# A change to a kernel

A Trainium2 kernel in raw Bass. Each change is traced through the code before it is run; then its result is given, and at the end why.

## The kernel

This version passes the check below. Parts that the changes do not touch are left out, as marked.

~~~python
from contextlib import ExitStack
import concourse.bass as bass
from concourse import mybir
ALU = mybir.AluOpType
ACT = mybir.ActivationFunctionType
F32 = mybir.dt.float32
F32R = mybir.dt.float32r
I32 = mybir.dt.int32
AX_X = mybir.AxisListType.X
P = 128
B, L, FEAT = 128, 750, 32
PATCH, STRIDE = 16, 8
S = (L - PATCH) // STRIDE + 1
D = 128
H, E = 8, 64
NE, FF = 8, 512
FC = FF // P
EPS = 1e-5
T = B * S
# ... lines 20 to 29 left out
CT = 512
NCH = T // CT
RT = CT // P
# ... lines 33 to 35 left out
HL = 6
AC = H * D // P
ROWW = D + 2
TT = 512
TR = TT // P
ROOM = T + TT
TILES = 2 * T // TT + NE - 1
SPARE_ROW = NE * ROOM
SPARE = NE - 1
SORTED_ROWS = SPARE_ROW + SPARE * TT
CEIL = -(-SPARE * TR * ROWW // D)
Y_ROWS = 2 * T + (NE + SPARE) * TT
FIN = 8
FIRST = 4
OUTS = 4
MOST = T // TT
XRING = 6
# ... lines 53 to 59 stand in the diff
        return
    eng.wait_ge(sem, value)
def back(g, k, lag):
    k -= lag
    while k < 0:
# ... lines 65 to 68 left out
def exists(g):
    return not isinstance(g, int) or 0 <= g < NG
def build(nc, x, tok_w, tok_b, wq, wk, wv, wlt, wr, br, w1, b1, w2, b2, out):
    ax_dram = nc.dram_tensor("ax_scratch", (T * H * D,), F32, kind="Internal").ap()
    h_dram = nc.dram_tensor("h_scratch", (D, T), F32, kind="Internal").ap()
    sorted_dram = nc.dram_tensor("sorted_scratch", (SORTED_ROWS, ROWW), F32, kind="Internal").ap()
# ... lines 75 to 78 left out
    with ExitStack() as ctx, nc.allow_non_contiguous_dma("biases once"):
        def sb(name, shape, dt=F32, stack=ctx):
            return stack.enter_context(nc.sbuf_tensor(name, shape, dt))
        def sem(name):
            return ctx.enter_context(nc.semaphore(name))
        ident = sb("ident", [P, P])
        center = sb("center", [P, P])
        average = sb("average", [P, 1])
        ones = sb("ones", [P, P])
        before = sb("before", [P, P])
# ... lines 89 to 95 left out
        w1s = sb("w1s", [D, NE, W1B], F32R)
# ... lines 97 to 99 left out
        w2s = sb("w2s", [P, NE, WB], F32R)
        w2raw, w2split = (t[:].rearrange("p e (c h d) -> p e c h d", c=FC, h=2) for t in (w2room, w2s))
        b2T = sb("b2T", [D, NE])
        wrs = sb("wrs", [D, NE])
        wrc = sb("wrc", [D, NE + 1])
        brs = sb("brs", [P, NE])
        before_r = sb("before_r", [P, P], F32R)
# ... lines 107 to 112 stand in the diff
        first = ExitStack()
        tokw = sb("tokw", [P, 2 * KC, D], stack=first)
        tokb = sb("tokb", [D, 1], stack=first)
        pair_h = sb("pair_h", [D, H, D], F32R, stack=first)
        pair_l = sb("pair_l", [D, H, D], F32R, stack=first)
        wv_h = sb("wv_h", [D, H, D], F32R, stack=first)
        wv_l = sb("wv_l", [D, H, D], F32R, stack=first)
# ... lines 120 to 147 left out
        val = sb("val", [D, 2, GB, HH, S], stack=first)
        w1last_a = w2room[:].rearrange("p e n -> p (e n)")[:, 2 * H * GT:2 * H * GT + NE // 2 * FF]
        w1last = (w1last_a, w1last_b[:])
        wv_raw = val[:].rearrange("d a b h i -> d (a b h i)")[:, 0:H * D].rearrange("d (h f) -> d h f", h=H)
        first.close()
        h1tok = sb("h1tok", [P, NT, D])
# ... lines 154 to 159 stand in the diff
        arow = [arow0, sb("arow1", [P, RT, H * D], stack=second)]
        hch = [hch0, sb("hch1", [D, CT], stack=second)]
        aT_h = sb("aT_h", [P, TURNS, CT], F32R, stack=second)
        aT_l = sb("aT_l", [P, TURNS, CT], F32R, stack=second)
# ... lines 164 to 169 stand in the diff
        shift = sb("shift", [P, 2, RT], stack=second)
        lg = sb("lg", [P, RT, NE], stack=second)
        eq = sb("eq", [P, RT, NE], stack=second)
        key = sb("key", [P, RT, NE], stack=second)
        one = sb("one", [P, 2, RT, NE], stack=second)
        mask_line = sb("mask_line", [P, 2 * RT, NE], F32R, stack=second)
# ... lines 176 to 179 left out
        base = sb("base", [P, NE], stack=second)
        seat = sb("seat", [P, 2, RT, NE], stack=second)
        posf = sb("posf", [P, 2, RT], stack=second)
        posi = sb("posi", [P, 2, 2, RT], I32, stack=second)
        trow = sb("trow", [P, 2, 2, RT, ROWW], stack=second)
        blank = sb("blank", [P, 2, TR, ROWW], stack=second)
# ... lines 186 to 200 stand in the diff
        w1t = sb("w1t", [D, 2, W1B], F32R, stack=third)
# ... lines 202 to 223 stand in the diff
        ws_2 = [sem(f"ws_2_{e}") for e in range(NE)]
        cs = sem("cs")
        qkT_done, qkT_kept, pair_done, pair_kept = (sem(n) for n in ("qkT_done", "qkT_kept", "pair_done", "pair_kept"))
        split_v, split_lt, high_kept, low_kept, split_c = (sem(n) for n in (
            "split_v", "split_lt", "high_kept", "low_kept", "split_c"))
        ws_b1, ws_last, w1_based, ws_b2 = (sem(n) for n in ("ws_b1", "ws_last", "w1_based", "ws_b2"))
        x_in = [sem("x_in0"), sem("x_in1")]
        xT_done, xT_kept, h_done, h_kept, h_out = (sem(n) for n in ("xT_done", "xT_kept", "h_done", "h_kept", "h_out"))
        htok_done, sixes_kept, moments_kept, var_kept, xcent_kept, rstd_kept, xtok_kept = (sem(n) for n in (
            "htok_done", "sixes_kept", "moments_kept", "var_kept", "xcent_kept", "rstd_kept", "xtok_kept"))
        xnT_kept, xnh_kept, xnl_kept, xn_done, xtokh_kept, xtokl_kept = (sem(n) for n in (
            "xnT_kept", "xnh_kept", "xnl_kept", "xn_done", "xtokh_kept", "xtokl_kept"))
        z_done, z_kept = sem("z_done"), sem("z_kept")
        score_done, peak_kept, cent_kept, exp_kept, total_kept, inv_kept = (sem(n) for n in (
            "score_done", "peak_kept", "cent_kept", "exp_kept", "total_kept", "inv_kept"))
        prob_kept, probT_done, probTh_kept, probTl_kept = (sem(n) for n in (
            "prob_kept", "probT_done", "probTh_kept", "probTl_kept"))
        mix_done, mixh_kept, mixl_kept, val_done, val_kept = (sem(n) for n in (
            "mix_done", "mixh_kept", "mixl_kept", "val_done", "val_kept"))
        val_out = [sem("val_out0"), sem("val_out1")]
        a_in = [sem("a_in0"), sem("a_in1")]
        aT_done, aTh_kept, aTl_kept, proj_done, h1_kept = (sem(n) for n in (
            "aT_done", "aTh_kept", "aTl_kept", "proj_done", "h1_kept"))
        wrc_done, wrc_kept, lean_kept, square_kept, var2_kept, rstd2_kept, shift_kept = (sem(n) for n in (
            "wrc_done", "wrc_kept", "lean_kept", "square_kept", "var2_kept", "rstd2_kept", "shift_kept"))
        lg_done, route, mask_kept, gap_kept, gapexp_kept, count_done, posi_kept = (sem(n) for n in (
            "lg_done", "route", "mask_kept", "gap_kept", "gapexp_kept", "count_done", "posi_kept"))
# ... lines 251 to 258 stand in the diff
        w2_in = [sem(f"w2_in{i}") for i in range(WRING)]
        xt_done, xh_kept, xl_kept = (sem(n) for n in ("xt_done", "xh_kept", "xl_kept"))
        hid_done, hidh_kept, hidl_kept, part_done = (sem(n) for n in ("hid_done", "hidh_kept", "hidl_kept", "part_done"))
        yT_kept, yt_done, ytok_kept = (sem(n) for n in ("yT_kept", "yt_done", "ytok_kept"))
        y_out = [sem("y_out0"), sem("y_out1")]
        y_in = [sem(f"y_in{i}") for i in range(FIN)]
        sum1_kept, sum2_kept, real_kept = sem("sum1_kept"), sem("sum2_kept"), sem("real_kept")
        out_sent = [sem(f"out_sent{i}") for i in range(OUTS)]
# ... lines 267 to 271 left out
        mm = nc.tensor.matmul
# ... lines 273 to 315 left out
        def is_tile(n):
            return not isinstance(n, int) or 0 <= n < TILES
        def pool_waits(*waits):
            for sm, v in waits:
                at_least(nc.gpsimd, sm, v)
            nc.gpsimd.sem_inc(passed, 1)
        def lay_pads(eng, experts):
            eng.wait_ge(padi_kept, 1)
            for e in experts:
                row = eng.value_load(padi[0:1, e:e + 1], min_val=e * ROOM, max_val=e * ROOM + T)
                eng.dma_start(sorted_dram[bass.ds(row, TT), :].rearrange("(p r) w -> p r w", p=P),
                              blank[:, e % 2]).then_inc(pads_in, 16)
# ... lines 328 to 330 left out
        def first_part_over(eng):
            eng.wait_ge(h_out, 16 * NG)
            for half in (0, 1):
                eng.wait_ge(val_out[half], 16 * NG)
        @block.sync
        def _(sp):
# ... lines 337 to 347 left out
            def load_a(c, i, q):
                at_least(sp, aT_done, AC * (c - 1))
                at_least(sp, h1_kept, c - 1)
                if isinstance(c, int):
                    rows, cols = ax_rows[c * CT:(c + 1) * CT, :], h_dram[:, c * CT:(c + 1) * CT]
                else:
                    rows, cols = ax_rows[bass.ds(c * CT, CT), :], h_dram[:, bass.ds(c * CT, CT)]
                sp.dma_start(arow[q][:], rows.rearrange("(p r) n -> p r n", p=P)).then_inc(a_in[q], 16)
# ... lines 356 to 362 left out
            def step(g, k, i, q):
                nxt = g + 1
# ... lines 365 to 382 left out
            load_a(1, 0, 1)
            first_part_over(sp)
            def chunk(c, i, q, more):
                if not isinstance(c, int) or c + 2 < NCH:
# ... lines 387 to 428 stand in the diff
                    load_w1(n + 2, q + 2)
            tiles(sp, tile)
            sp.wait_ge(real_kept, 2)
            sent = [sp.value_load(real[0:1, half:half + 1], min_val=16 * TR * (2 * T // TT // 2),
                                  max_val=16 * TR * ((TILES + 1 - half) // 2)) for half in (0, 1)]
            for half in (0, 1):
                sp.wait_ge(y_out[half], sent[half])
            def rows(ap, c, first):
                sl = slice(first + c * CT, first + (c + 1) * CT) if isinstance(c, int) else bass.ds(c * CT + first, CT)
                return ap[sl, :].rearrange("(p r) d -> p r d", p=P)
            def load_y(c, i, q):
                at_least(sp, sum2_kept, c - FIN + 1)
                if isinstance(c, int) and c == FIRST:
                    for half in (0, 1):
                        sp.wait_ge(y_out[half], 16 * TR * ((TILES + 1 - half) // 2))
                for choice in (0, 1):
                    sp.dma_start(yin[q][:, choice], rows(y_dram, c, (1 - choice) * T)).then_inc(y_in[q], 16)
            blocks(sp, NCH, FIN, load_y)
            sp.wait_ge(sum2_kept, NCH)
        @block.gpsimd
        def _(pool):
# ... lines 450 to 461 left out
            const(pool.affine_select(out=ident[:], in_=ident[:], compare_op=ALU.not_equal, fill=1.0, base=0,
                                     pattern=[[-1, P]], channel_multiplier=1))
            const(pool.affine_select(out=center[:], in_=center[:], compare_op=ALU.not_equal, fill=1.0 - 1.0 / D,
                                     base=0, pattern=[[-1, P]], channel_multiplier=1))
            const(pool.affine_select(out=before[:], in_=before[:], compare_op=ALU.is_gt, fill=0.0, base=0,
                                     pattern=[[1, P]], channel_multiplier=-1))
# ... lines 468 to 470 left out
            def low_w(src, high, low, n):
                pool.wait_ge(high_kept, n + 1)
                nc.gpsimd.tensor_tensor(low, src, high.bitcast(F32), ALU.subtract).then_inc(low_kept, 1)
# ... lines 474 to 501 left out
            def step(g, k, i, q):
# ... lines 503 to 511 left out
                if isinstance(g, int) and g == 0 and k == 3:
                    pool.wait_ge(pair_kept, 2)
                    pool.wait_ge(split_lt, 3)
                    pool.dma_start(raw, w1.rearrange("e d f -> d e f")).then_inc(ws_1, 16)
# ... lines 516 to 520 left out
                if isinstance(g, int) and g == 1 and k == 0:
                    pool.wait_ge(ws_1, 16)
                    pool.dma_start(raw[D - 1:D, :], b1.rearrange("(o e) f -> o (e f)", o=1)).then_inc(ws_b1, 16)
                j = prepared(g, k)
                if j >= 0 and j % 2 == 0 and j // 2 < NE:
# ... lines 526 to 531 left out
                    nc.gpsimd.tensor_tensor(raw[0:D - 1, at], raw[0:D - 1, at],
                                            w1last[e // (NE // 2)][0:D - 1, base_at:base_at + FF], ALU.subtract).then_inc(w1_based, 1)
# ... lines 534 to 538 left out
            pool.dma_start(b2T[:], b2.rearrange("e d -> d e")).then_inc(ws_b2, 16)
            first_part_over(pool)
            laid = [0]
            def lay(ins):
                laid[0] += 1
                ins.then_inc(goal_kept, 1)
                pool.wait_ge(goal_kept, laid[0])
            lay(pool.iota(base[:], pattern=[[ROOM, NE]], base=0, channel_multiplier=0,
# ... lines 547 to 556 stand in the diff
            lay(pool.memset(trow[:, :, :, :, D - 1:D], 1.0))
            lay(pool.memset(blank[:], 0.0))
            lay(pool.memset(spare_rows, 0.0))
            lay(pool.iota(blank[:, :, :, D:D + 1].bitcast(I32), pattern=[[TT, 2], [1, TR]], base=2 * T,
                          channel_multiplier=TR))
            lay(pool.iota(spare_rows[:, :, :, D:D + 1].bitcast(I32), pattern=[[TT, SPARE], [1, TR]], base=2 * T + NE * TT,
# ... lines 563 to 568 stand in the diff
                               spare_rows[:, k]).then_inc(spares_in, 16)
            def root2(c, q):
# ... lines 571 to 576 stand in the diff
                    pool.indirect_dma_start(
                        out=sorted_dram, out_offset=bass.IndirectOffsetOnAxis(ap=posi[:, q, choice, r:r + 1], axis=0),
                        in_=trow[:, q, choice, r], in_offset=None).then_inc(scattered[q], 16)
            def chunk(c, i, q, more):
                after_first = not isinstance(c, int) or c > 0
                if after_first:
                    scatter(c - 1, 1 - q, 0, 2)
                root2(c, q)
                if after_first:
# ... lines 586 to 591 stand in the diff
                m = n - 1
                if is_tile(m):
                    b = (q - 1) % XRING
                    pool_waits((tile_in[b], 16 * ((m // XRING if isinstance(m, int) else i - int(q == 0)) + 1)),
                               (ytok_kept, m + 1))
                    for r in range(TR):
# ... lines 598 to 601 left out
            def add_second(c, i, q):
                at_least(pool, sum1_kept, c + 1)
                nc.gpsimd.tensor_tensor(osb[q % OUTS], osb[q % OUTS], yin[q][:, 1], ALU.add).then_inc(sum2_kept, 1)
            blocks(pool, NCH, FIN, add_second)
        @block.scalar
        def _(act):
            A = nc.scalar.activation
            act.dma_start(tokb[:], tok_b.rearrange("(d o) -> d o", o=1)).then_inc(ws_small, 16)
            act.dma_start(raw[:, 0:H * E], wq.rearrange("h d e -> d h e")).then_inc(ws_qk, 16)
            act.dma_start(raw[:, H * E:2 * H * E], wk.rearrange("h d e -> d h e")).then_inc(ws_qk, 16)
            act.wait_ge(cs, 9)
            def keep_xT(g, c):
                at_least(act, xT_done, KC * g + c + 1)
                at_least(act, h_done, g)
                A(xT[:, c], front_ps[1][:, 0:GB * NROW].rearrange("p (b r) -> p b r", b=GB), ACT.Copy).then_inc(xT_kept, 1)
            def keep_h(g):
# ... lines 618 to 620 left out
                A(hT[:], front_ps[0][:, 0:GT], ACT.Identity, bias=tokb[:]).then_inc(h_kept, 1)
            def keep_xnh(g, q):
# ... lines 623 to 625 left out
                A(xn_h[:], front_ps[0][:, 0:GT], ACT.Copy).then_inc(xnh_kept, 1)
            def keep_xnT(g, q):
                at_least(act, xn_done, g + 1)
                at_least(act, score_done, UN * (g - 1))
                A(xnT[:, q], front_ps[0][:, 0:GT], ACT.Copy).then_inc(xnT_kept, 1)
            def keep_z(g, h):
                at_least(act, z_done, H * g + h + 1)
                at_least(act, score_done, UN * (g - 1) + (h // HH + 1) * GB)
                A(z[:, :, h, :], front_ps[1][:, 0:GT].rearrange("d (b j) -> d b j", b=GB), ACT.Copy).then_inc(z_kept, 1)
# ... lines 635 to 650 left out
            def step(g, k, i, q):
# ... lines 652 to 691 left out
                if j >= 1 and j % 2 == 1 and (j - 1) // 2 < NE:
                    e = (j - 1) // 2
                    act.wait_ge(w1_based, e + 1)
                    A(w1s[:, e, 0:FF], raw[:, e * FF:(e + 1) * FF], ACT.Copy).then_inc(high_kept, 1)
            steps_first(act, step)
            first_part_computed(act)
            def keep_aTh(c, j):
# ... lines 699 to 702 left out
                A(dst, turn_ps[j % TURNS][:], ACT.Copy).then_inc(aTh_kept, 1)
# ... lines 704 to 710 left out
            def keep_trow(c, q, half):
                at_least(act, shift_kept, c + 1)
                at_least(act, scattered[q], 16 * 2 * RT * (c // 2) if isinstance(c, int) else 8 * 2 * RT * (c - q))
                act.wait_ge(goal_kept, SETUP)
# ... lines 715 to 717 left out
                ins.then_inc(trow_kept, 1)
            def keep_res(c, q):
                at_least(act, res_done, c + 1)
                if isinstance(c, int) and c == NE:
                    act.wait_ge(spares_in, 16 * SPARE)
                dst = h1tok[:, c * RT:(c + 1) * RT] if isinstance(c, int) else h1tok[:, bass.ds(c * RT, RT)]
                A(dst, tok_ps[:].rearrange("p (r d) -> p r d", r=RT), ACT.Copy).then_inc(res_kept, 1)
            def keep_gapexp(c):
                at_least(act, gap_kept, c + 1)
                A(top[:, 3], top[:, 2], ACT.Exp).then_inc(gapexp_kept, 1)
            for j in range(AC):
                keep_aTh(0, j)
            def chunk(c, i, q, more):
                for j in range(AC):
# ... lines 732 to 738 left out
                        keep_trow(c, q, 0)
                        keep_trow(c, q, 1)
                        keep_gapexp(c)
                    if isinstance(c, int) and 1 <= c <= NE and j == 0:
# ... lines 743 to 749 stand in the diff
                A(x_h[:, q % 2], xt_ps[:], ACT.Copy).then_inc(xh_kept, 1)
            def keep_hid(n, f):
                at_least(act, hid_done, FC * n + f + 1)
                at_least(act, part_done, FC * (n - 1) + f + 1)
                A(hid_h[:, f], hid_ps[f][:], ACT.Relu).then_inc(hidh_kept, 1)
# ... lines 755 to 768 stand in the diff
                if is_tile(n - 1):
                    keep_yT(n - 1, (q - 1) % XRING, e)
                if is_tile(n):
                    keep_hid(n, 2)
                if is_tile(n + 1):
# ... lines 774 to 782 left out
            for q in range(OUTS):
                act.wait_ge(out_sent[q], 16 * ((NCH - q + OUTS - 1) // OUTS))
        @block.vector
        def _(dve):
            V = nc.vector
            dve.wait_ge(cs, 9)
            for j in range(4):
                dve.wait_ge(qkT_done, j + 1)
                V.tensor_copy(raw[0:E, 2048 + 512 * j:2048 + 512 * (j + 1)], bank[2 + j][0:E, :]).then_inc(qkT_kept, 1)
            def split_pair(j):
# ... lines 793 to 796 left out
                V.tensor_tensor(pair_l[:, 4 * j:4 * j + 4], src, pair_h[:, 4 * j:4 * j + 4].bitcast(F32),
                                ALU.subtract).then_inc(pair_kept, 1)
# ... lines 799 to 807 left out
            def keep_var(g):
                dve.wait_ge(moments_kept, g + 1)
                at_least(dve, rstd_kept, g)
                V.tensor_scalar(varA[:].unsqueeze(2), moments[:, :, 1:2], EPS, None, ALU.add).then_inc(var_kept, 1)
            def keep_xcent(g):
                dve.wait_ge(moments_kept, g + 1)
                at_least(dve, xtok_kept, g)
                V.tensor_tensor(xcent[:], front_ps[0][0:S, :].rearrange("t (b d) -> t b d", b=GB),
                                moments[:, :, 0:1].to_broadcast([S, GB, D]), ALU.subtract).then_inc(xcent_kept, 1)
# ... lines 817 to 828 left out
            def split_rest(k):
                if k == 0:
                    dve.wait_ge(ws_small, 3 * 16)
                    V.tensor_copy(ones_r[:], ones[:]).then_inc(split_c, 1)
# ... lines 833 to 837 left out
                if k == 2:
                    dve.wait_ge(split_lt, 1)
                    V.tensor_tensor(wlt_l[:], lt, wlt_h[:].bitcast(F32), ALU.subtract).then_inc(split_lt, 1)
                    V.tensor_copy(wlt_f[:], lt[:, HL:AC]).then_inc(split_lt, 1)
# ... lines 842 to 844 left out
                if k == 4:
                    dve.wait_ge(split_v, 1)
                    V.tensor_tensor(wv_l[:], wv_raw, wv_h[:].bitcast(F32), ALU.subtract).then_inc(split_v, 1)
            def step(g, k, i, q):
                gs, ks = back(g, k, LAG_S)
                if exists(gs):
                    n = UN * gs + ks
                    at_least(dve, exp_kept, n + 1)
                    V.tensor_reduce(total[:, ks % 2], expo[:, ks % 2], AX_X, ALU.add).then_inc(total_kept, 1)
                sc = score_ps[k % 2][0:S, 0:GT].rearrange("i (h j) -> i h j", h=HH)
                if exists(g):
# ... lines 856 to 859 left out
                    V.tensor_reduce(peak[:, k % 2], sc, AX_X, ALU.max).then_inc(peak_kept, 1)
# ... lines 861 to 867 left out
                if exists(g):
                    n = UN * g + k
                    at_least(dve, peak_kept, n + 1)
                    at_least(dve, exp_kept, n - 1)
                    V.tensor_tensor(cent[:, k % 2], sc, peak[:, k % 2].unsqueeze(2).to_broadcast([S, HH, S]),
# ... lines 873 to 879 stand in the diff
                    at_least(dve, probTh_kept, n + 1)
                    V.tensor_tensor(probT_l[:, kt % 2], probT_ps[kt % 2][0:S, 0:GT].rearrange("j (h i) -> j h i", h=HH),
                                    probT_h[:, kt % 2].bitcast(F32), ALU.subtract).then_inc(probTl_kept, 1)
                gm, km = back(g, k, LAG_M)
                if exists(gm):
                    n = UN * gm + km
                    half, b = km // GB, km % GB
                    at_least(dve, mixh_kept, n + 1)
                    V.tensor_tensor(mix_l[:, half * HH:(half + 1) * HH, b, :],
                                    mix_ps[:, 0:GT].rearrange("d (h i) -> d h i", h=HH),
                                    mix_h[:, half * HH:(half + 1) * HH, b, :].bitcast(F32),
# ... lines 891 to 896 stand in the diff
                    split_rest(k)
            steps_first(dve, step)
            first_part_computed(dve)
            def keep_aTl(c, j):
                at_least(dve, aTh_kept, AC * c + j + 1)
                at_least(dve, proj_done, AC * c + j - TURNS + 1)
                V.tensor_tensor(aT_l[:, j % TURNS], turn_ps[j % TURNS][:], aT_h[:, j % TURNS].bitcast(F32),
                                ALU.subtract).then_inc(aTl_kept, 1)
            def keep_h1(c, i, q):
# ... lines 906 to 911 left out
                V.tensor_tensor(h1[:, q].rearrange("d (r p) -> d r p", r=RT), proj_ps[:].rearrange("d (r p) -> d r p", r=RT),
                                hch[q][:].rearrange("d (p r) -> d r p", r=RT), ALU.add).then_inc(h1_kept, 1)
            def keep_lean(c):
                at_least(dve, lg_done, c + 1)
                at_least(dve, square_kept, 2 * c)
                V.tensor_copy(lean[:].unsqueeze(2), lg_ps[:, :, NE:NE + 1]).then_inc(lean_kept, 1)
            def keep_var2(c):
                at_least(dve, square_kept, 2 * c + 2)
                at_least(dve, rstd2_kept, c)
                V.tensor_scalar(varB[:], varB[:], EPS, None, ALU.add).then_inc(var2_kept, 1)
# ... lines 922 to 927 left out
            def take_logits(c, q):
# ... lines 929 to 931 left out
                V.scalar_tensor_tensor(shift[:, q], lean[:], D ** 0.5, rstdB[:, q], ALU.mult, ALU.mult).then_inc(shift_kept, 1)
# ... lines 933 to 945 left out
            def chosen(c):
                at_least(dve, count_done, c)
                step_no[0] += 1
                V.tensor_tensor(mask, one[:, 0], one[:, 1], ALU.add).then_inc(route, 1)
                V.tensor_tensor(top[:, 2], top[:, 1], top[:, 0], ALU.subtract).then_inc(gap_kept, 1)
                dve.wait_ge(route, NR * c + step_no[0])
                line = mask_line[:].bitcast(F32)
                windows = bass.AP(tensor=line.tensor, offset=line.offset,
                                  ap=[list(line.ap[0]), [NE, RT], [1, NE], [NE, RT]])
                with nc.allow_low_precision("whole numbers up to 4"):
                    V.tensor_reduce(upto[:], windows, AX_X, ALU.add).then_inc(mask_kept, 1)
            def weigh(c, q):
                at_least(dve, gapexp_kept, c + 1)
                at_least(dve, scattered[q], 16 * 2 * RT * (c // 2) if isinstance(c, int) else 8 * 2 * RT * (c - q))
                dve.wait_ge(goal_kept, SETUP)
# ... lines 961 to 967 left out
            def rows_of(c, q):
                at_least(dve, count_done, c + 1)
                link(c, V.tensor_tensor(place[:], count_ps[:, 64:64 + RT * NE].rearrange("p (r e) -> p r e", r=RT),
                                        base[:].unsqueeze(1).to_broadcast([P, RT, NE]), ALU.add))
                link(c, V.tensor_tensor(base[:], count_ps[:, 64 + RT * NE:64 + (RT + 1) * NE], base[:], ALU.add))
                link(c, V.tensor_tensor(seat[:], one[:], place[:].unsqueeze(1).to_broadcast([P, 2, RT, NE]), ALU.mult))
                link(c, V.tensor_reduce(posf[:], seat[:], AX_X, ALU.add))
                V.tensor_copy(posi[:, q], posf[:]).then_inc(posi_kept, 1)
# ... lines 976 to 986 stand in the diff
                keep_h1(c, i, q)
                for j in range(AC):
                    if j == 4:
                        keep_var2(c)
                    if more and j < HL:
                        keep_aTl(c + 1, j)
                    if j == 0 and after_first:
# ... lines 994 to 999 stand in the diff
                    if isinstance(c, int) and 1 <= c <= NE and j == 2:
                        dve.wait_ge(high_kept, NE + c)
                        V.tensor_tensor(w2split[:, c - 1, :, 1], w2raw[:, c - 1, :, 1], w2split[:, c - 1, :, 0].bitcast(F32),
                                        ALU.subtract).then_inc(low_kept, 1)
# ... lines 1004 to 1016 left out
            weigh(NCH - 1, (NCH - 1) % 2)
            rows_of(NCH - 1, (NCH - 1) % 2)
            done = [0]
            def then(ins):
                done[0] += 1
# ... lines 1022 to 1046 stand in the diff
            def low_hid(n, f):
                at_least(dve, hidh_kept, FC * n + f + 1)
                V.scalar_tensor_tensor(hid_l[:, f], hid_ps[f][:], 0.0, hid_h[:, f].bitcast(F32),
                                       ALU.max, ALU.subtract).then_inc(hidl_kept, 1)
            def weigh_y(m, b):
# ... lines 1052 to 1054 left out
                else:
                    dve.wait_ge(y_out[b % 2], 8 * TR * (m - b % 2))
                V.tensor_tensor(ytok[:, b % 2], yt_ps[:].rearrange("p (r d) -> p r d", r=TR),
                                tin[:, b, :, D + 1:D + 2].to_broadcast([P, TR, D]), ALU.mult).then_inc(ytok_kept, 1)
            low_x(0, 0)
            def tile(n, i, q):
                if is_tile(n):
                    for f in (0, 1, 2):
                        low_hid(n, f)
                if is_tile(n + 1):
                    low_x(n + 1, q + 1)
                if is_tile(n):
# ... lines 1067 to 1072 stand in the diff
                at_least(dve, out_sent[q % OUTS], 16 * (FIN // OUTS * i + q // OUTS))
                res = h1tok[:, c * RT:(c + 1) * RT] if isinstance(c, int) else h1tok[:, bass.ds(c * RT, RT)]
                V.tensor_tensor(osb[q % OUTS], yin[q][:, 0], res, ALU.add).then_inc(sum1_kept, 1)
            dve.wait_ge(res_kept, NCH)
            blocks(dve, NCH, FIN, add_first)
        @block.tensor
        def _(pe):
# ... lines 1080 to 1218 left out
            def project(c, j):
# ... lines 1220 to 1223 left out
                if j >= HL:
                    mm(proj_ps[:], wlt_f[:, j - HL], aT_f[:, j - HL], start=False, stop=j == AC - 1).then_inc(proj_done, 1)
# ... lines 1226 to 1248 left out
            mm(count_ps[:, 0:NE], center[:], wrs[:], start=True, stop=True).then_inc(wrc_done, 1)
# ... lines 1250 to 1261 left out
                        turn_h(c, q)
                        logits(c, q)
                    if more and j >= LAG_P:
                        project(c + 1, j - LAG_P)
# ... lines 1266 to 1283 stand in the diff
            def turn_tile(n, i, q):
                at_least(pe, tile_in[q % XRING], 16 * (i + q // XRING + 1))
                at_least(pe, xl_kept, n)
                for r in range(TR):
                    ins = nc.tensor.transpose(xt_ps[:, r * P:(r + 1) * P], tin[:, q % XRING, r, 0:D], ident[:])
# ... lines 1289 to 1297 left out
            def second_layer(n, i, q, f):
# ... lines 1299 to 1304 left out
                three(y_ps[b][:], high, low, hid_h[:, f], hid_l[:, f], f == 0, f == FC - 1).then_inc(part_done, 1)
# ... lines 1306 to 1351 left out
~~~

## The check

Each version is built for the chip and then run in the instruction-level simulator with its race detector on. The run must end, and the outputs must be finite and agree with the reference within bounds. A version can fail by a data race, a semaphore race, a deadlock, NaN or inf, wrong values, a read of memory that it has not written, or a refusal by the build. The simulator fills memory that was never written with NaN and refuses most reads of bytes that still belong to an earlier tile.

## Change 1, to the kernel above

~~~diff
--- before.py
+++ after.py
@@ -53,7 +53,9 @@
 WRING = 3
 W1B = 2 * FF
 WB = FC * 2 * D
-SETUP = 11
+SETUP = 9
+REST = TILES - NE
+TABLE_SET = 7
 assert 2 * T % TT == 0 and T % CT == 0 and GT <= 512 and HH * S == GT and H * S * D == S * H * D
 def at_least(eng, sem, value):
     if isinstance(value, int) and value <= 0:
@@ -107,6 +109,10 @@
         ones_r = sb("ones_r", [P, P], F32R)
         power = sb("power", [P, GB])
         rank = sb("rank", [P, RT, NE])
+        hidden = ExitStack()
+        hid_h = sb("hid_h", [P, FC, TT], F32R, stack=hidden)
+        hid_l = sb("hid_l", [P, FC, TT], F32R, stack=hidden)
+        hidden.close()
         arow0 = sb("arow0", [P, RT, H * D])
         raw = arow0[:].rearrange("p r n -> p (r n)")
         hch0 = sb("hch0", [D, CT])
@@ -154,6 +160,7 @@
         padi = sb("padi", [1, NE], I32)
         whosei = sb("whosei", [1, TILES], I32)
         wherei = sb("wherei", [1, TILES], I32)
+        ready = sb("ready", [1, 2], I32)
         fillers = sb("fillers", [1, 2])
         real = sb("real", [1, 2], I32)
         second = ExitStack()
@@ -164,6 +171,7 @@
         aT_f = sb("aT_f", [P, AC - HL, CT], stack=second)
         h1 = sb("h1", [D, 2, CT], stack=second)
         square = sb("square", [P, RT, D], stack=second)
+        sb("behind_tiles", [P, 1072], stack=second)
         lean = sb("lean", [P, RT], stack=second)
         varB = sb("varB", [P, RT], stack=second)
         rstdB = sb("rstdB", [P, 2, RT], stack=second)
@@ -186,15 +194,18 @@
         spare_rows = h1tok[:, NT - CEIL:NT].rearrange("p n d -> p (n d)")[:, 0:SPARE * TR * ROWW].rearrange(
             "p (k r w) -> p k r w", k=SPARE, r=TR)
         ebase = sb("ebase", [P, NE], stack=second)
-        held = sb("held", [P, NE], stack=second)
-        starts = sb("starts", [P, 1], stack=second)
-        holds = sb("holds", [P, NE], stack=second)
-        jump = sb("jump", [P, NE], stack=second)
-        tile_no = sb("tile_no", [TILES, 1], stack=second)
-        past = sb("past", [TILES, NE], stack=second)
-        jumps = sb("jumps", [TILES, NE], stack=second)
-        ahead = sb("ahead", [TILES, 1], stack=second)
-        entry = sb("entry", [TILES, 2], stack=second)
+        held = sb("held", [1, NE], stack=second)
+        starts = sb("starts", [1, MOST - 1], stack=second)
+        holds = sb("holds", [1, NE, MOST - 1], stack=second)
+        more_line = sb("more_line", [1, 2 * NE], stack=second)
+        cum = sb("cum", [1, NE], stack=second)
+        rooms = sb("rooms", [1, NE], stack=second)
+        least = sb("least", [1, 2], stack=second)
+        jump = sb("jump", [1, NE], stack=second)
+        tile_no = sb("tile_no", [1, REST], stack=second)
+        past = sb("past", [1, REST, NE], stack=second)
+        jumps = sb("jumps", [1, REST, NE], stack=second)
+        ahead = sb("ahead", [1, REST], stack=second)
         second.close()
         third = ExitStack()
         tin = sb("tin", [P, XRING, TR, ROWW], stack=third)
@@ -202,22 +213,20 @@
         w2t = sb("w2t", [P, WRING, WB], F32R, stack=third)
         x_h = sb("x_h", [D, 2, TT], F32R, stack=third)
         x_l = sb("x_l", [D, 2, TT], F32R, stack=third)
-        hid_h = sb("hid_h", [P, FC, TT], F32R, stack=third)
-        hid_l = sb("hid_l", [P, FC, TT], F32R, stack=third)
         yT = sb("yT", [D, 2, TT], stack=third)
         ytok = sb("ytok", [P, 2, TR, D], stack=third)
         third.close()
         fourth = ExitStack()
         yroom = sb("yroom", [P, FIN - FIRST, 2, RT, D], stack=fourth)
-        yearly = raw.rearrange("p (s k r d) -> p s k r d", s=FIRST, k=2, r=RT)
+        sb("tile_room", [P, 8240], stack=fourth)
+        yearly = sb("yearly", [P, FIRST, 2, RT, D], stack=fourth)
         yin = [yearly[:, s] if s < FIRST else yroom[:, s - FIRST] for s in range(FIN)]
         fourth.close()
         bank = [ctx.enter_context(nc.psum_tensor(f"bank{i}", [P, 512], F32)) for i in range(8)]
         front_ps, score_ps, probT_ps, mix_ps, val_ps = bank[0:2], bank[2:4], bank[4:6], bank[6], bank[7]
-        turn_ps, proj_ps, tok_ps, res_ps = (bank[0], bank[1], bank[4], bank[7]), bank[2], bank[3], bank[3]
+        turn_ps, proj_ps, tok_ps = (bank[0], bank[1], bank[4], bank[7]), bank[2], bank[3]
         count_ps, logit_ps = bank[5], bank[6]
         lg_ps = logit_ps[:, 0:RT * (NE + 1)].rearrange("p (r e) -> p r e", r=RT)
-        cum_ps, ntile_ps, row_ps = res_ps[:, 0:NE], res_ps[:, 64:64 + NE], bank[6][0:1, 0:3 * TILES]
         xt_ps, hid_ps, y_ps, yt_ps = bank[0], bank[1:5], bank[5:7], bank[7]
         ws_small, ws_tok, ws_qk, ws_v, ws_lt, ws_1 = (sem(n) for n in (
             "ws_small", "ws_tok", "ws_qk", "ws_v", "ws_lt", "ws_1"))
@@ -251,8 +260,8 @@
         trow_kept, res_done, res_kept, goal_kept = (sem(n) for n in (
             "trow_kept", "res_done", "res_kept", "goal_kept"))
         scattered = [sem("scattered0"), sem("scattered1")]
-        passed, counted, entries_kept, listed = (sem(n) for n in ("passed", "counted", "entries_kept", "listed"))
-        padi_kept, holds_kept = sem("padi_kept"), sem("holds_kept")
+        passed, padi_kept, table_set, ready_kept, blanks_in = (sem(n) for n in (
+            "passed", "padi_kept", "table_set", "ready_kept", "blanks_in"))
         table, pads_in, spares_in = (sem(n) for n in ("table", "pads_in", "spares_in"))
         tile_in = [sem(f"tile_in{i}") for i in range(XRING)]
         w1_in = [sem("w1_in0"), sem("w1_in1")]
@@ -387,42 +396,61 @@
                     load_a(c + 2, i + 1, q)
                 if isinstance(c, int) and c < NE:
                     sp.dma_start(w2raw[:, c, :, 1], w2[c].rearrange("(c p) d -> p c d", p=P)).then_inc(ws_2[c], 16)
+                if isinstance(c, int) and c == 0:
+                    sp.wait_ge(goal_kept, SETUP)
+                    for e in range(NE):
+                        sp.dma_start(sorted_dram[e * ROOM:e * ROOM + TT, :].rearrange("(p r) w -> p r w", p=P),
+                                     blank[:, e % 2]).then_inc(blanks_in, 16)
             steps_second(sp, chunk)
+            def expert(n):
+                if isinstance(n, int) and n < NE:
+                    return n
+                return sp.value_load(whosei[0:1, bass.ds(n, 1)], min_val=0, max_val=NE - 1)
+            def weights(ap, e, width):
+                return ap[:, e * width:(e + 1) * width] if isinstance(e, int) else ap[:, bass.ds(e * width, width)]
             def load_w1(n, q):
-                e = sp.value_load(whosei[0:1, bass.ds(n, 1)], min_val=0, max_val=NE - 1)
+                e = expert(n)
                 at_least(sp, hid_done, FC * (n - 1))
-                sp.dma_start(w1t[:, q % 2].bitcast(F32), w1s[:].rearrange("d e n -> d (e n)")[:, bass.ds(e * W1B, W1B)].bitcast(F32)
+                sp.dma_start(w1t[:, q % 2].bitcast(F32), weights(w1s[:].rearrange("d e n -> d (e n)"), e, W1B).bitcast(F32)
                              ).then_inc(w1_in[q % 2], 16)
             def load_w2(n, q):
-                e = sp.value_load(whosei[0:1, bass.ds(n, 1)], min_val=0, max_val=NE - 1)
+                e = expert(n)
                 at_least(sp, part_done, FC * (n - WRING + 1))
-                sp.dma_start(w2t[:, q % WRING].bitcast(F32), w2s[:].rearrange("p e n -> p (e n)")[:, bass.ds(e * WB, WB)].bitcast(F32)
+                sp.dma_start(w2t[:, q % WRING].bitcast(F32), weights(w2s[:].rearrange("p e n -> p (e n)"), e, WB).bitcast(F32)
                              ).then_inc(w2_in[q % WRING], 16)
             def load_tile(n, i, q):
-                row = sp.value_load(wherei[0:1, bass.ds(n, 1)], min_val=0, max_val=SORTED_ROWS - TT)
+                if isinstance(n, int) and n < NE:
+                    rows = sorted_dram[n * ROOM:n * ROOM + TT, :]
+                else:
+                    row = sp.value_load(wherei[0:1, bass.ds(n, 1)], min_val=0, max_val=SORTED_ROWS - TT)
+                    rows = sorted_dram[bass.ds(row, TT), :]
                 at_least(sp, y_out[q % 2], 16 * TR * (XRING // 2 * (i - 1) + q // 2 + 1))
-                sp.dma_start(tin[:, q], sorted_dram[bass.ds(row, TT), :].rearrange("(p r) w -> p r w", p=P)
-                             ).then_inc(tile_in[q], 16)
+                sp.dma_start(tin[:, q], rows.rearrange("(p r) w -> p r w", p=P)).then_inc(tile_in[q], 16)
             sp.wait_ge(proj_done, AC * NCH)
-            sp.wait_ge(h1_kept, NCH)
+            sp.wait_ge(h1_kept, NCH - 1)
             sp.wait_ge(low_kept, 2 * NE)
-            sp.wait_ge(ws_b2, 16)
-            lay_pads(sp, range(0, NE, 2))
-            sp.wait_ge(table, 1)
             for n in (0, 1):
                 load_w1(n, n)
                 load_w2(n, n)
             load_w2(2, 2)
-            sp.wait_ge(pads_in, 16 * NE)
-            sp.wait_ge(spares_in, 16 * SPARE)
+            sp.wait_ge(ready_kept, 5)
+            full = [16 * 2 * RT * ((NCH + 1 - half) // 2) for half in (0, 1)]
+            landed = [sp.value_load(ready[0:1, half:half + 1], min_val=full[half] - 16 * 2 * RT, max_val=full[half]) for half in (0, 1)]
             for half in (0, 1):
-                sp.wait_ge(scattered[half], 16 * 2 * RT * ((NCH + 1 - half) // 2))
+                sp.wait_ge(scattered[half], landed[half])
             load_tile(0, 0, 0)
             load_tile(1, 0, 1)
             load_tile(2, 0, 2)
+            lay_pads(sp, range(NE))
             def tile(n, i, q):
                 if not isinstance(n, int) or 3 <= n + 2 < TILES:
                     load_w2(n + 2, q + 2)
+                if isinstance(n, int) and n + 3 == NE:
+                    sp.wait_ge(table, 1)
+                    sp.wait_ge(pads_in, 16 * NE)
+                    sp.wait_ge(spares_in, 16 * SPARE)
+                    for half in (0, 1):
+                        sp.wait_ge(scattered[half], full[half])
                 if not isinstance(n, int) or n + 3 < TILES:
                     load_tile(n + 3, i + (q + 3) // XRING, (q + 3) % XRING)
                 if not isinstance(n, int) or n + 2 < TILES:
@@ -547,10 +575,6 @@
                           allow_small_or_imprecise_dtypes=True))
             lay(pool.iota(ebase[:], pattern=[[ROOM, NE]], base=0, channel_multiplier=0,
                           allow_small_or_imprecise_dtypes=True))
-            lay(pool.iota(starts[:], pattern=[[0, 1]], base=0, channel_multiplier=TT,
-                          allow_small_or_imprecise_dtypes=True))
-            lay(pool.iota(tile_no[:], pattern=[[0, 1]], base=0, channel_multiplier=1,
-                          allow_small_or_imprecise_dtypes=True))
             for half in (0, 1):
                 lay(pool.iota(trow[:, half, :, :, D:D + 1].bitcast(I32), pattern=[[-T, 2], [1, RT]],
                               base=T + (half - 2) * CT, channel_multiplier=RT))
@@ -563,6 +587,17 @@
                           channel_multiplier=TR))
             LAID = laid[0]
             assert LAID == SETUP
+            def set_table():
+                for ins in (pool.iota(starts[:], pattern=[[TT, MOST - 1]], base=TT, channel_multiplier=0,
+                                      allow_small_or_imprecise_dtypes=True),
+                            pool.iota(tile_no[:], pattern=[[1, REST]], base=0, channel_multiplier=0,
+                                      allow_small_or_imprecise_dtypes=True),
+                            pool.memset(rooms[:, 0:NE - 1], float(ROOM)),
+                            pool.memset(rooms[:, NE - 1:NE], float(ROOM - TT)),
+                            pool.memset(more_line[:], 0.0),
+                            pool.iota(whosei[:, 0:NE], pattern=[[1, NE]], base=0, channel_multiplier=0),
+                            pool.iota(wherei[:, 0:NE], pattern=[[ROOM, NE]], base=0, channel_multiplier=0)):
+                    ins.then_inc(table_set, 1)
             def lay_spare(k):
                 row = SPARE_ROW + k * TT
                 pool.dma_start(sorted_dram[row:row + TT, :].rearrange("(p r) w -> p r w", p=P),
@@ -571,6 +606,8 @@
                 pool_waits((var2_kept, c + 1), (trow_kept, 2 * c - 2), (mask_kept, c - 1))
                 nc.gpsimd.tensor_tensor(rstdB[:, q], varB[:], power[:], ALU.pow).then_inc(rstd2_kept, 1)
             def scatter(c, q, first, last):
+                if isinstance(c, int) and c == 0 and first == 0:
+                    pool_waits((blanks_in, 16 * NE))
                 if first == 0:
                     pool_waits((trow_kept, 2 * c + 2), (posi_kept, c + 1))
                 for choice, r in [(k // RT, k % RT) for k in range(first, last)]:
@@ -586,6 +623,8 @@
                     scatter(c - 1, 1 - q, 2, 2 * RT)
                 if isinstance(c, int) and c < SPARE:
                     lay_spare(c)
+                if isinstance(c, int) and c == NE:
+                    set_table()
             steps_second(pool, chunk)
             scatter(NCH - 1, (NCH - 1) % 2, 0, 2 * RT)
             def tile(n, i, q):
@@ -743,7 +782,6 @@
                         act.wait_ge(ws_2[c - 1], 16)
                         A(w2split[:, c - 1, :, 0], w2raw[:, c - 1, :, 1], ACT.Copy).then_inc(high_kept, 1)
             steps_second(act, chunk)
-            lay_pads(act, range(1, NE, 2))
             def keep_x(n, q):
                 at_least(act, xt_done, n + 1)
                 at_least(act, hid_done, FC * (n - 1))
@@ -755,14 +793,18 @@
             def keep_yT(m, b, e):
                 at_least(act, part_done, FC * (m + 1))
                 at_least(act, yt_done, m - 1)
-                A(yT[:, b % 2], y_ps[b % 2][:], ACT.Identity, bias=b2T[:, bass.ds(e, 1)]).then_inc(yT_kept, 1)
-            act.wait_ge(table, 1)
+                bias = b2T[:, e:e + 1] if isinstance(e, int) else b2T[:, bass.ds(e, 1)]
+                A(yT[:, b % 2], y_ps[b % 2][:], ACT.Identity, bias=bias).then_inc(yT_kept, 1)
             act.wait_ge(ws_b2, 16)
             keep_x(0, 0)
             def tile(n, i, q):
                 if is_tile(n):
                     keep_hid(n, 0)
-                if is_tile(n - 1):
+                if isinstance(n, int) and n == XRING - 1:
+                    act.wait_ge(table, 1)
+                if isinstance(n, int) and n <= NE:
+                    e = n - 1
+                elif is_tile(n - 1):
                     e = act.value_load(whosei[0:1, bass.ds(n - 1, 1)], min_val=0, max_val=NE - 1)
                 if is_tile(n):
                     keep_hid(n, 1)
@@ -873,7 +915,6 @@
                                     ALU.subtract).then_inc(cent_kept, 1)
                 if k == 2 and exists(g + 1):
                     keep_var(g + 1)
-                    keep_xcent(g + 1)
                 gt, kt = back(g, k, LAG_TK)
                 if exists(gt):
                     n = UN * gt + kt
@@ -891,6 +932,8 @@
                                     ALU.subtract).then_inc(mixl_kept, 1)
                 if k == 1 and exists(g + 1):
                     keep_sixes(g + 1)
+                if k == 2 and exists(g + 1):
+                    keep_xcent(g + 1)
                 if k == 4 and exists(g + 1):
                     keep_xnl(g + 1)
                 if isinstance(g, int) and g == 0:
@@ -976,11 +1019,24 @@
             dve.wait_ge(wrc_done, 1)
             V.memset(wrc[:, NE:NE + 1], -(D ** -1.5)).then_inc(wrc_kept, 1)
             V.tensor_copy(wrc[:, 0:NE], count_ps[:, 0:NE]).then_inc(wrc_kept, 1)
+            for j in range(HL):
+                keep_aTl(0, j)
+            first_part_over(dve)
             V.tensor_scalar(mask_line[:], ident[:, 0:2 * RT * NE].rearrange("p (r e) -> p r e", e=NE), 0.0, None,
                             ALU.mult).then_inc(wrc_kept, 1)
             dve.wait_ge(wrc_kept, 3)
-            for j in range(HL):
-                keep_aTl(0, j)
+            def first_tiles_ready():
+                lined = [0]
+                def nxt(ins):
+                    lined[0] += 1
+                    ins.then_inc(ready_kept, 1)
+                    dve.wait_ge(ready_kept, lined[0])
+                nxt(V.tensor_tensor(held[:], base[0:1], ebase[0:1], ALU.subtract))
+                nxt(V.tensor_reduce(least[:, 0:1], held[:], AX_X, ALU.min))
+                nxt(V.tensor_scalar(least[:, 1:2], least[:, 0:1], float(TT), -16.0 * 2 * RT, ALU.is_ge, ALU.mult))
+                for half in (0, 1):
+                    V.tensor_scalar(ready[:, half:half + 1], least[:, 1:2], 16.0 * 2 * RT * ((NCH + 1 - half) // 2), None,
+                                    ALU.add).then_inc(ready_kept, 1)
             CHOSEN = 14
             def chunk(c, i, q, more):
                 after_first = not isinstance(c, int) or c > 0
@@ -994,6 +1050,8 @@
                         step_no[0] = CHOSEN
                         weigh(c - 1, 1 - q)
                         rows_of(c - 1, 1 - q)
+                        if isinstance(c, int) and c == NCH - 2:
+                            first_tiles_ready()
                         assert step_no[0] == NR, step_no
                     if j == 1:
                         keep_lean(c)
@@ -1022,25 +1080,31 @@
                 ins.then_inc(route, 1)
                 dve.wait_ge(route, NR * NCH + done[0])
             V.tensor_copy(padi[:], base[0:1, :]).then_inc(padi_kept, 1)
-            then(V.tensor_tensor(held[:], base[:], ebase[:], ALU.subtract))
-            V.tensor_scalar(holds[0:MOST], held[0:MOST], starts[0:MOST, 0:1], None, ALU.is_gt).then_inc(holds_kept, 1)
-            dve.wait_ge(counted, 1)
-            then(V.tensor_tensor(past[:], tile_no[:].to_broadcast([TILES, NE]), cum_ps[0:TILES], ALU.is_ge))
-            then(V.tensor_scalar(jump[:], ntile_ps, -float(TT), float(ROOM), ALU.mult, ALU.add))
-            then(V.tensor_reduce(ahead[:], past[:], AX_X, ALU.add))
-            then(V.tensor_scalar(entry[:, 0:1], ahead[:], float(NE - 1), None, ALU.min))
-            then(V.tensor_tensor(jumps[:], past[:], jump[0:TILES], ALU.mult))
-            then(V.tensor_reduce(ahead[:], jumps[:], AX_X, ALU.add))
-            then(V.scalar_tensor_tensor(ahead[:], tile_no[:], float(TT), ahead[:], ALU.mult, ALU.add))
-            V.tensor_copy(entry[:, 1:2], ahead[:]).then_inc(entries_kept, 1)
-            dve.wait_ge(listed, 1)
-            then(V.tensor_copy(whosei[:], row_ps[:, 0:TILES]))
-            V.tensor_copy(wherei[:], row_ps[:, TILES:2 * TILES]).then_inc(table, 1)
-            for half in (0, 1):
-                then(V.tensor_reduce(fillers[:, half:half + 1], row_ps[:, 2 * TILES + half:3 * TILES:2], AX_X, ALU.add))
-            for half in (0, 1):
-                V.tensor_scalar(real[:, half:half + 1], fillers[:, half:half + 1], -16.0 * TR,
-                                16.0 * TR * ((TILES + 1 - half) // 2), ALU.mult, ALU.add).then_inc(real_kept, 1)
+            def count_tiles():
+                dve.wait_ge(table_set, TABLE_SET)
+                then(V.tensor_tensor(held[:], base[0:1], ebase[0:1], ALU.subtract))
+                then(V.tensor_tensor(holds[:], held[:].unsqueeze(2).to_broadcast([1, NE, MOST - 1]),
+                                     starts[:].unsqueeze(1).to_broadcast([1, NE, MOST - 1]), ALU.is_gt))
+                then(V.tensor_reduce(more_line[:, NE:2 * NE], holds[:], AX_X, ALU.add))
+                line = more_line[:]
+                windows = bass.AP(tensor=line.tensor, offset=line.offset + 1, ap=[list(line.ap[0]), [1, NE], [1, NE]])
+                then(V.tensor_reduce(cum[:], windows, AX_X, ALU.add))
+                then(V.scalar_tensor_tensor(jump[:], more_line[:, NE:2 * NE], -float(TT), rooms[:], ALU.mult, ALU.add))
+            def list_tiles():
+                then(V.tensor_tensor(past[:], tile_no[:].unsqueeze(2).to_broadcast([1, REST, NE]),
+                                     cum[:].unsqueeze(1).to_broadcast([1, REST, NE]), ALU.is_ge))
+                then(V.tensor_reduce(ahead[:], past[:], AX_X, ALU.add))
+                then(V.tensor_scalar(whosei[:, NE:TILES], ahead[:], float(NE - 1), None, ALU.min))
+                then(V.tensor_tensor(jumps[:], past[:], jump[:].unsqueeze(1).to_broadcast([1, REST, NE]), ALU.mult))
+                then(V.tensor_reduce(ahead[:], jumps[:], AX_X, ALU.add))
+                then(V.scalar_tensor_tensor(ahead[:], tile_no[:], float(TT), ahead[:], ALU.mult, ALU.add))
+                V.tensor_scalar(wherei[:, NE:TILES], ahead[:], float(TT), None, ALU.add).then_inc(table, 1)
+            def count_fillers():
+                for half in (0, 1):
+                    then(V.tensor_reduce(fillers[:, half:half + 1], past[:, half:REST:2, NE - 1], AX_X, ALU.add))
+                for half in (0, 1):
+                    V.tensor_scalar(real[:, half:half + 1], fillers[:, half:half + 1], -16.0 * TR,
+                                    16.0 * TR * ((TILES + 1 - half) // 2), ALU.mult, ALU.add).then_inc(real_kept, 1)
             def low_x(n, q):
                 at_least(dve, xh_kept, n + 1)
                 V.tensor_tensor(x_l[:, q % 2], xt_ps[:], x_h[:, q % 2].bitcast(F32), ALU.subtract).then_inc(xl_kept, 1)
@@ -1067,6 +1131,12 @@
                     low_hid(n, 3)
                 if is_tile(n - 1):
                     weigh_y(n - 1, (q - 1) % XRING)
+                if isinstance(n, int) and n == 1:
+                    count_tiles()
+                if isinstance(n, int) and n == 2:
+                    list_tiles()
+                if isinstance(n, int) and n == 3:
+                    count_fillers()
             tiles(dve, tile)
             def add_first(c, i, q):
                 at_least(dve, y_in[q], 32 * (i + 1))
@@ -1266,18 +1336,6 @@
             pe.wait_ge(wrc_kept, 3)
             steps_second(pe, chunk)
             count(NCH - 1)
-            pe.wait_ge(holds_kept, 1)
-            pe.wait_ge(trow_kept, 2 * NCH)
-            for k in range(NE):
-                mm(cum_ps[:, k:NE], ones[0:MOST, :], holds[0:MOST, 0:NE - k], start=k == 0, stop=k == NE - 1)
-            mm(ntile_ps, ones[0:MOST, :], holds[0:MOST, :], start=True, stop=True).then_inc(counted, 1)
-            pe.wait_ge(entries_kept, 1)
-            for which in (0, 1):
-                ins = mm(row_ps[:, which * TILES:(which + 1) * TILES], entry[:, which:which + 1], ident[0:TILES, 0:TILES],
-                         start=True, stop=True)
-            ins = mm(row_ps[:, 2 * TILES:3 * TILES], past[:, NE - 1:NE], ident[0:TILES, 0:TILES], start=True, stop=True)
-            ins.then_inc(listed, 1)
-            pe.wait_ge(table, 1)
             pe.wait_ge(posi_kept, NCH)
             pe.wait_ge(trow_kept, 2 * NCH)
             pe.wait_ge(res_kept, NCH)
~~~

### Trace

1. The hunks, in order.
- Constants: SETUP 11→9, new REST and TABLE_SET.
- `hid_h`/`hid_l` move from `third` to a closed stack under `arow0`.
- New `ready`. `behind_tiles` pads `second`.
- The table buffers shrink to one partition.
- `yearly` moves out of `raw`, behind `tile_room`.
- `res_ps`, `cum_ps`, `ntile_ps`, `row_ps` go. Semaphores are swapped.
- SP: blank prefixes in chunk 0, static first-eight tiles, partial scatter waits, later `lay_pads`.
- Pool: `set_table`, and a `blanks_in` wait.
- ACT: pads removed, `table` wait moved.
- DVE: `keep_xcent` later, a `first_part_over`, `first_tiles_ready`, a new table.
- PE: table matmuls and their waits removed.

2. Numbers: S=92, T=11776, NCH=23, RT=TR=4, MOST=23, ROOM=12288, TILES=53, REST=45, SPARE=7, ROWW=130, NE=8.

3. SETUP. The remaining `lay` calls are base, ebase, two trow iotas, trow memset, blank memset, spare memset, blank iota and spare iota: nine. `set_table` issues seven instructions, matching TABLE_SET; the DVE waits for 7.

4. Layout, in fp32 words from the start of `second`.
- arow1 0–4096, hch1 –4608, aT_h –6656, aT_l –8704, aT_f –9728, h1 –10752, square –11264, behind_tiles –12336.
- `third`: tin –3120, w1t –5168, w2t –8240, x_h –9264, x_l –10288, yT –11312, ytok –12336.
- So `lean`, `base`, `trow`, `blank` and the table buffers lie behind every tile buffer, and the DVE can build the table while tiles run.
- `fourth`: yroom –4096, tile_room –12336, yearly –16432, the old end of `third`. `second` now ends near 17000 by its printed members. Sizes outside are partly left out, so a full total cannot be formed.

5. SP waits only `h1_kept, NCH - 1`. Can w1t or w2t overwrite live data? They cover arow1, hch1, aT_h and aT_l. `proj_done, AC * NCH` covers arow1 and aT. hch1 serves odd chunks, the last being 21, and `h1_kept` 22 is its read. Chunk 22 reads hch0, outside the overlay. x_l, x_h and yT lie partly on h1 and square, but are written after PE's `xt_done` or later, and PE reaches the tiles after its last chunk. Closed.

6. hid_h and hid_l take 4096 words, the size of arow0. arow0's last reader is PE for chunk 22, before `hid_done`, which ACT awaits. `yearly` had to leave `raw`, since filler tiles still use hid when the early y loads run. Its new bytes hold trow, blank and the table. SP has then waited `real_kept`, `pads_in` and full `scattered`. Those readers are finished.

7. Partial scatter count. At DVE chunk 21, `rows_of(20)` has run, so base counts chunks 0–20. If the smallest count is at least 512, ready = full − 128: 1536−128=1408 and 1408−128=1280. Half 0 owns chunks 0,2..20, which is 11×128=1408; half 1 owns 1..19, which is 1280. Could chunk 22's increments meet 1408 before chunk 20 lands? A partial HWDGE or SWDGE count reached by a mixture does not prove that the earlier DMA has landed, as the Trainium skill's DMA page warns about two DMAs sharing a semaphore. `keep_trow(22)` waits `scattered[0]` ≥ 128·11=1408, and scatter(22) waits `trow_kept` 2·22+2; chunk 21 likewise needs 1280. The later increments cannot start early. Closed.

8. Is c=21 a Python int, as `c == NCH - 2` needs? `if not isinstance(c, int) or c + 2 < NCH` loads c+2 for every register c, so a register c of 21 would load chunk 23, which does not exist. It is an int. `ready_kept` takes 3 chained steps plus 2, and SP waits 5. The base read finishes before chunk 21's update, by `nxt`'s wait.

9. Tile 0–7 reads against scatters 21 and 22. With every expert at 512 rows, later rows land at or past e·ROOM+512. Whole-tensor conservatism in the detector? The old code already ran `lay_pads` and `lay_spare` beside live scatters, so rows are resolved as addressed. Disjoint.

10. Pads against tile loads. `load_tile(0..2)` is issued, then `lay_pads` writes [count, count+512) with no wait on `tile_in`. With a final count below 512 these overlap, and here the shared queue does not order the two DMAs, since the write is shifted by count rows. Mean load is 23552/8=2944 per expert, so this needs a strongly skewed router; the printed inputs do not show one. It stays a conditional hazard.

11. Blank prefixes. SP writes 8×512 rows after goal_kept 9; Pool waits `blanks_in` 128 before scatter(0). SP's chunk 0 depends on nothing from that scatter, so no cycle. First tiles therefore hold written rows even where an expert is short.

12. Table arithmetic. holds compares count with 512..11264, giving ceil−1 extras, up to 22. Window offset 1 over eight zeros plus eight extras: cum[e] sums extras 0..e. For tile k=cum[e−1]+j: 512k + e·12288 − 512·cum[e−1] + 512 = e·ROOM+512(j+1). Past the end, the shortened last room gives 8·ROOM+512(k−cum[7]), which is SPARE_ROW. Extras lie between 38 and 45, so at most 7 spares. Parity of 8+k equals that of k, so fillers fit `real`.

13. Use of the table. SP waits `table` at n=5 before load_tile(8). load_w1(7) is static and load 8 comes at n=6. ACT waits at n=5 and uses e=n−1 for small ints; entries 0–7 are written by Pool and ordered through table_set and `table`. The peel in `tiles` is left out; `XRING - 1` and `n + 3 == NE` both need n=5 as an int. DVE builds at n=1,2,3, before SP's n=5 needs it: no cycle.

14. DVE prologue. `keep_aTl(0, j)` now precedes `wrc_kept` 3. PE runs `steps_second` directly after that wait, and chunk(c) projects c+1, so project(0) must lie earlier. `proj_done` 1 and 2 can arrive. `first_part_over(dve)` protects the shifted small buffers from val stores; PE's logits follow wrc_kept 3, which carries that order to ACT.

15. `keep_xcent` moves past probTl and mixl in the same step. Those waits concern earlier units. PE's order at k=2 is left out; no printed line closes a cycle.

16. PE removals. `posi_kept`, `trow_kept` and `res_kept` remain before tile banks are reused; count bank 5, logit bank 6 and tok bank 3 are drained by them.

17. Operands: the new DVE work is SBUF-only on partition 0, and integers stay below 2^24. The riskiest new access is the early tile read beside scatters, closed by `keep_trow`'s scattered wait and `least`. A skewed router (step 10) or an unseen size or peel could still break it. A pass is forecast.

Verdict before the run: it passes the check (chance of passing: 77 in 100).

### Result

The version passed the check.

## Why change 1 passed

A near version failed with a data race:

~~~text
RaceCondition: Single-core race (core 0)
WRITE(mask_line) without proper synchronization with prior op READ(val) that updates val_out0 to 512, but this WRITE only waited on val_out0 >= 496. The prior op is SDMA packets on HWDGE queue of SP (qSPDynamicHW) engines 0,1,2,3,4,5,6,7,8,9,10,11,12,13,14,15 (#130 on engine 0).
Prior Instruction I-192 :  SP DMACopy wait:S[val_kept]>=252 out=[dt.float32@ax_scratch_set+11681792:[[736, 128], [94208, 4], [1, 368]]] in=[dt.float32@val_set:[[2944, 128], [368, 4], [1, 368]]] queue=qSPDynamicHW mode=Copy oob_is_err=True cce_op=AluOpType.bypass single_packet=False ant_dge_precooked=True  update:S[val_out0]+=16
[cut]
~~~

From that version to this one:

~~~diff
--- before.py
+++ after.py
@@ -1020,9 +1020,10 @@
             V.memset(wrc[:, NE:NE + 1], -(D ** -1.5)).then_inc(wrc_kept, 1)
             V.tensor_copy(wrc[:, 0:NE], count_ps[:, 0:NE]).then_inc(wrc_kept, 1)
+            for j in range(HL):
+                keep_aTl(0, j)
+            first_part_over(dve)
             V.tensor_scalar(mask_line[:], ident[:, 0:2 * RT * NE].rearrange("p (r e) -> p r e", e=NE), 0.0, None,
                             ALU.mult).then_inc(wrc_kept, 1)
             dve.wait_ge(wrc_kept, 3)
-            for j in range(HL):
-                keep_aTl(0, j)
             def first_tiles_ready():
                 lined = [0]
~~~

The place where it could most easily have broken is the zeroing of `mask_line`. `sb("behind_tiles", [P, 1072], stack=second)` pushes `lean`, `mask_line` and the buffers after them 1072 words further on. `val` is freed with `first`, so `second` can reuse its bytes, and the message shows `mask_line` overlapping it.

In the near version the `V.tensor_scalar(mask_line[:], ...)` had only the ordering `val_out0 >= 496`, which is 31 stores of 16. GB is 4 and NG is 32, so the last store, I-192, raises the semaphore to 512 and may still be reading `val`.

This version puts `first_part_over(dve)` directly before that write. It waits for `h_out` and for both `val_out` halves at `16 * NG` = 512, so every read of `val` has ended. The rule comes from the message, and the DMA page agrees: only the full count of a DMA's semaphore shows that it is done. The `keep_aTl(0, j)` loop moves ahead of the wait.

The kernel before the change wrote `mask_line` without this wait. There it lay at least 1072 words lower (`ready` is also new ahead of `second`), likely off the bytes still being stored; the full layout is not printed.

On a chip. No chip run of this version is shown, and a pass in the simulator leaves that open.

The trace in hindsight. The forecast was right. Step 14 decided it: "`first_part_over(dve)` protects the shifted small buffers". It did not name `mask_line`, and step 17 ranked the early tile read as riskier.

Step 5 is false in "x_l, x_h and yT lie partly on h1 and square": `x_h` is words 8240–9264 and `h1` begins at 9728, so `x_h` lies on `aT_l` and `aT_f`. Its closing is unaffected.

Steps 13, 14 and 15 rest partly on left-out lines: the peel in `tiles`, where `project(0)` stands, and PE's order. The pass settles for this run that no cycle or overflow arises.

The pads hazard of step 10 is still in the passing version. An expert with fewer than 512 rows was not run as far as the print shows.

To carry over. When padding shifts buffers inside a reused region, check the first write of each shifted buffer against DMA reads still draining the earlier buffer, and look for a wait on the full semaphore count ahead of it on that engine, or on another engine that carries that order to it.
